# A change to a kernel

A Trainium2 kernel in raw Bass. Each change is traced through the code before it is run; then its result is given, and at the end why.

## The inputs

From the reference program:

~~~python
kernel_name = 'mk_prb_d1_jaxref_r4_e9536c'
_drawn_inputs = setup_inputs
def setup_inputs(seed: int=0):
    np.random.seed(seed)
    _w = jnp.asarray
    def _L0_attn_setup():
        import jax, jax.numpy as jnp
        import numpy as np
        D_MODEL = 256
        N_HEADS = 16
        D_HEAD = D_MODEL // N_HEADS
        B, T = (2, 512)
        EPS = 1e-05
        key = jax.random.key(seed)
        ks = jax.random.split(key, 5)
        s = 1.0 / np.sqrt(D_MODEL)
        return {'x': jax.random.normal(ks[0], (B, T, D_MODEL), dtype=jnp.float32), 'W_q': jax.random.normal(ks[1], (D_MODEL, D_MODEL), dtype=jnp.float32) * s, 'W_k': jax.random.normal(ks[2], (D_MODEL, D_MODEL), dtype=jnp.float32) * s, 'W_v': jax.random.normal(ks[3], (D_MODEL, D_MODEL), dtype=jnp.float32) * s, 'W_o': jax.random.normal(ks[4], (D_MODEL, D_MODEL), dtype=jnp.float32) * s, 'gn_weight': jnp.ones((D_MODEL,), dtype=jnp.float32), 'gn_bias': jnp.zeros((D_MODEL,), dtype=jnp.float32)}
    _L0_attn_in = _L0_attn_setup()
    def _L0_ffn_setup():
        import jax, jax.numpy as jnp
        import numpy as np
        D, H, O, E, TOPK = (256, 1024, 256, 8, 2)
        B, L = (2, 512)
        ROUTE_SCALE = 1.0
        key = jax.random.key(seed)
        ks = jax.random.split(key, 7)
        gb = float(np.sqrt(6.0 / (E + D)))
        return {'x': jax.random.normal(ks[0], (B, L, D), dtype=jnp.float32), 'gate_w': jax.random.uniform(ks[1], (E, D), jnp.float32, -gb, gb), 'gate_b': jnp.zeros((E,), jnp.float32), 'w1': jax.random.normal(ks[2], (E, D, H), jnp.float32) * 0.02, 'b1': jnp.zeros((E, H), jnp.float32), 'w2': jax.random.normal(ks[3], (E, H, O), jnp.float32) * 0.02, 'b2': jnp.zeros((E, O), jnp.float32)}
    _L0_ffn_in = _L0_ffn_setup()
    _d = {'L0_attn_x': _L0_attn_in['x'], 'L0_attn_W_q': _L0_attn_in['W_q'], 'L0_attn_W_k': _L0_attn_in['W_k'], 'L0_attn_W_v': _L0_attn_in['W_v'], 'L0_attn_W_o': _L0_attn_in['W_o'], 'L0_attn_gn_weight': _L0_attn_in['gn_weight'], 'L0_attn_gn_bias': _L0_attn_in['gn_bias'], 'L0_ffn_gate_w': _L0_ffn_in['gate_w'], 'L0_ffn_gate_b': _L0_ffn_in['gate_b'], 'L0_ffn_w1': _L0_ffn_in['w1'], 'L0_ffn_b1': _L0_ffn_in['b1'], 'L0_ffn_w2': _L0_ffn_in['w2'], 'L0_ffn_b2': _L0_ffn_in['b2']}
    _x0 = _d['L0_attn_x']
    _d['L0_attn_x'] = jax.random.normal(jax.random.fold_in(jax.random.key(seed), 1), (4, 1024, 256), dtype=_x0.dtype)
    del _x0
    return _d
def setup_inputs(seed=0):
    import zlib
    import numpy as np
    out = dict(_drawn_inputs(seed))
    spreads = {'L0_attn_gn_weight': (1.0, 0.2),
     'L0_attn_gn_bias': (0.0, 0.1),
     'L0_ffn_gate_b': (0.0, 0.721),
     'L0_ffn_b1': (0.0, 0.474),
     'L0_ffn_b2': (0.0, 0.1)}
    factors = {}
    for name, (base, spread) in spreads.items():
        noise = np.random.default_rng([zlib.crc32(name.encode()), seed]).standard_normal(out[name].shape)
        drawn = base * np.exp(spread * noise) if base else spread * noise
        out[name] = jnp.asarray(drawn.astype(out[name].dtype))
    for name, factor in factors.items():
        out[name] = (out[name] * factor).astype(out[name].dtype)
    return out
~~~

## The kernel

This version passes the check below. Parts that the changes do not touch are left out, as marked.

~~~python
from contextlib import ExitStack
import numpy as np
import concourse.bass as bass
from concourse import mybir
F32 = mybir.dt.float32
FR = mybir.dt.float32r
BF16 = mybir.dt.bfloat16
I32 = mybir.dt.int32
ALU = mybir.AluOpType
ACT = mybir.ActivationFunctionType
AX = mybir.AxisListType.X
P = 128
B, T, D = 4, 1024, 256
KC = D // P
NT = B * T // P
CB = T // P
H, DH = 16, 16
HP = P // DH
HB = 4
NB = H // HB
QH = 2
QR = QH * DH
E, F = 8, 1024
FC = F // P
SLOT = 256
SJ = SLOT // P
# ... lines 27 to 29 left out
GRP = 4
NG = NT // GRP
BIG = 1e30
W = D + 2
PASSES = ((0, 0), (0, 1), (1, 0))
# ... lines 35 to 59 left out
    at, where = 0, {}
# ... lines 61 to 64 left out
def run_steps(eng, first, last, lo, hi, step):
    for i in range(first, lo):
        step(i, i % 2)
    assert lo % 2 == 0 and hi % 2 == 0
    with eng.Fori(lo // 2, hi // 2) as pair:
        step(pair * 2, 0)
        step(pair * 2 + 1, 1)
    for i in range(hi, last):
        step(i, i % 2)
def within(n, count):
    return not isinstance(n, int) or 0 <= n < count
def wait(eng, sem, value):
    if isinstance(value, int) and value <= 0:
        return
    eng.wait_ge(sem, value)
def build(nc, where, x, wq_t, wkv_t, wo_t, gn, gate_t, gate_b, w1, w2, b1, b2, const, out):
# ... lines 81 to 86 left out
    with ExitStack() as ctx:
        def sb(name, shape, dt=F32):
            return ctx.enter_context(nc.sbuf_tensor(name, shape, dt))
        def sem(name):
            return ctx.enter_context(nc.semaphore(name))
        class Arena:
            def __init__(self, name, words, dt):
                self.t, self.words, self.at = sb(name, [P, words], dt), words, 0
            def __call__(self, *dims):
                n = int(np.prod(dims))
                a = self.t[:, self.at:self.at + n]
                self.at += n
                assert self.at <= self.words, (self.at, self.words)
                names = "abcd"[:len(dims)]
                if len(dims) > 1:
                    a = a.rearrange(f"p ({' '.join(names)}) -> p {' '.join(names)}",
                                    **{k: v for k, v in zip(names, dims)})
                return a
        cst = sb("cst", [P, const.shape[1]])
        C = {k: cst[:, a:b] for k, (a, b) in where.items()}
        ident = C["ident"]
        decay = C["decay"].rearrange("p (c i) -> p c i", c=KC)
        xn = sb("xn", [P, NT, D])
        y_t = xn[:].rearrange("p t (c i) -> p t c i", c=KC)
# ... lines 111 to 120 left out
        token_sets = sb("token_sets", [P, 2, P], BF16)
        mask_bf = sb("mask_bf", [P, NT * E], BF16)
# ... lines 123 to 130 stand in the diff
        logit_t = sb("logit_t", [E, 2, GRP * P])
        stats = sb("stats", [P, 2, GRP, 6])
# ... lines 133 to 135 left out
        rt = [ff(NT, E) for _ in range(6)]
        rs = sb("rs", [P, 6, NT])
        slot_expert = sb("slot_expert", [P, NS])
# ... lines 139 to 187 stand in the diff
        sums = ff(NT // 4, 4, D)
        assert NS % 2 == 1
# ... lines 190 to 194 left out
        ps = ctx.enter_context(nc.psum_tensor("ps", [P, 8, 512], F32))
        s = {}
        for name in (
            "consts_in gn_in wq_in wkv_in wo_in small_in w_split_h w_split_l zeroed spare_rows_out "
# ... lines 199 to 206 stand in the diff
            "h_psum h_f h_h h_l ys_psum ys_sum ys_sb pair_slot pairs_out spare out_sb out_done"
        ).split():
# ... lines 209 to 211 left out
        def _(sp):
# ... lines 213 to 244 left out
            sp.wait_ge(s["xt_psum"], 1)
            tokens_stage(2, 0)
            def chunk_step(i, par):
                if within(i + 3, NT):
                    wait(sp, s["xt_psum"], i + 2)
                    tokens_stage(i + 3, 1 - par)
                if within(i + 2, NT):
# ... lines 252 to 263 stand in the diff
                sp.dma_start(w1_raw[par], w1[e].rearrange("a p n -> (a p) n")).then_inc(s[f"w1_in{par}"], 16)
# ... lines 265 to 270 stand in the diff
                             xs_slots[bass.ds(sl, 1)].rearrange("a p d -> (a p) d")).then_inc(s[f"xs_in{par}"], 16)
            def bias_load(sl, par):
                e = expert(sl)
# ... lines 274 to 287 stand in the diff
            sp.wait_ge(s["pairs_out"], 32 * NS)
# ... lines 289 to 294 left out
            sp.wait_ge(s["spare_rows_out"], 16 * NS)
# ... lines 296 to 303 stand in the diff
            for n, dst in enumerate((wq, wkv, wo)):
                pool.wait_ge(s["w_split_h"], n + 1)
                flat = dst[:].rearrange("p s k n -> p s (k n)")
                nc.gpsimd.tensor_tensor(flat[:, 1], w_raw[n], flat[:, 0].bitcast(F32), ALU.subtract).then_inc(s["w_split_l"], 1)
            pool.wait_ge(s["spare_rows_out"], 16 * NS)
            def chunk_scatter(n, par):
                wait(pool, s["fence"], n)
                pool.wait_ge(s[f"rc{par}"], (n - par) * 24 + 48)
                nc.gpsimd.tensor_tensor(fence_out[:, 0:1], eps_col[:], eps_col[:], ALU.add).then_inc(s["fence"], 1)
                for k in range(2):
# ... lines 314 to 340 stand in the diff
                wait(pool, s["fence"], NT + sl)
                nc.gpsimd.tensor_tensor(fence_out[:, 0:1], eps_col[:], eps_col[:], ALU.add).then_inc(s["fence"], 1)
                for j in range(SJ):
# ... lines 344 to 350 stand in the diff
            def ln_std(g, par):
# ... lines 352 to 364 left out
            def step(g, par):
                if within(g + 1, NG):
                    ln_std(g + 1, 1 - par)
                if within(g, NG):
                    ln_copies(g, par)
                if within(g - 1, NG):
                    ln_logit_copy(g - 1, 1 - par)
            def proj_weight_high(n):
                dst, name = ((wq, "wq_in"), (wkv, "wkv_in"), (wo, "wo_in"))[n]
                act.wait_ge(s[name], 16)
                nc.scalar.activation(dst[:].rearrange("p s k n -> p s (k n)")[:, 0], w_raw[n], ACT.Copy).then_inc(s["w_split_h"], 1)
# ... lines 376 to 379 left out
            def w_high(k, sl, par):
                raw, parts_ = ((w1_raw, w1_r), (w2_raw, w2_r))[k]
# ... lines 382 to 444 stand in the diff
                nc.scalar.activation(xs_r[:, 0], ps[:, par, :], ACT.Copy).then_inc(s["xst_h"], 1)
# ... lines 446 to 457 left out
            def slot_step(sl, par):
# ... lines 459 to 465 left out
                hidden_high(sl, FC // 2 - 1)
# ... lines 467 to 478 stand in the diff
            nc.scalar.activation(gn_t[:, 5], gn_t[:, 4], ACT.Sqrt, bias=eps_col[:, 0:1]).then_inc(s["gn_std"], 1)
            run_steps(act, 2, NS, 2, NS - 1, slot_step)
            act.wait_ge(s["gn_ab"], 2)
            act.wait_ge(s["ys_psum"], NS - 1)
            scale = gn_ab[:, 0].rearrange("p b h c -> p (b h) c")
            shift = gn_ab[:, 1].rearrange("p b h c -> p (b h) c")
            def norm_half(hb):
                for c in range(KC):
                    nc.scalar.activation(y_t[:, hb * 4:hb * 4 + 4, c], y_t[:, hb * 4:hb * 4 + 4, c], ACT.Identity,
                                         scale=scale[:, hb:hb + 1, c], bias=shift[:, hb:hb + 1, c]).then_inc(s["yn_f"], 1)
# ... lines 489 to 495 left out
        def _(pe):
            pe.wait_ge(s["consts_in"], 16)
            pe.wait_ge(s["small_in"], 32)
            def parts(out_ap, lhs, rhs, start, stop, **kw):
                for n, (a, b) in enumerate(PASSES):
                    last = pe.matmul(out_ap, lhs(a), rhs(b), start=start and n == 0, stop=stop and n == 2, **kw)
                return last
# ... lines 503 to 528 left out
            for g in range(NG + 2):
# ... lines 530 to 536 stand in the diff
            def key_value_projection(n, par):
                pe.wait_ge(s["xt_h"], n + 1)
                pe.wait_ge(s["xt_l"], n + 1)
                for m, (a, b) in enumerate(PASSES):
                    for k in range(KC):
                        last = pe.matmul(ps[:, 4, :], xt[:, par, a, k * P:(k + 1) * P], wkv[:, b, k, :],
# ... lines 543 to 635 stand in the diff
            pe.wait_ge(s["w_split_l"], 3)
            key_value_projection(0, 0)
            query_projection(0, 0)
# ... lines 639 to 658 stand in the diff
                pe.wait_ge(s["xst_h"], sl + 1)
                pe.wait_ge(s["xst_l"], sl + 1)
                for hp in range(FC // 2):
                    wait(pe, s["h_f"], (sl - 1) * (FC // 2) + hp + 1 if not isinstance(sl, int) or sl else 0)
                    for o in range(2):
                        for m, (a, b) in enumerate(PASSES):
                            for k in range(KC):
                                at = k * F + (2 * hp + o) * P
# ... lines 667 to 670 left out
            def layer2(sl, par):
# ... lines 672 to 674 left out
                for hc in range(FC):
                    if hc % 2 == 0:
                        pe.wait_ge(s["h_l"], sl * (FC // 2) + hc // 2 + 1)
                    for j in range(SJ):
                        at = hc * SLOT + j * P
# ... lines 680 to 682 left out
            def slot_step(sl, par):
                layer1(sl, par)
# ... lines 685 to 694 stand in the diff
            pe.wait_ge(s["ys_sb"], 1)
            pe.matmul(ps[:, 6, 0:2 * B * KC], C["group_mean"], gn_t[:, 0:2].rearrange("p a b c -> p (a b c)"),
# ... lines 697 to 699 left out
            pe.wait_ge(s["xst_l"], NS)
            pe.wait_ge(s["h_f"], NS * (FC // 2))
# ... lines 702 to 714 left out
        def _(dve):
# ... lines 716 to 752 left out
            def chained(ins):
                count[0] += 1
                ins.then_inc(s["dve_route"], 1)
                dve.wait_ge(s["dve_route"], count[0])
# ... lines 757 to 768 left out
            by_expert = rest.rearrange("p t e -> p (t e)").rearrange("p (e t) -> p e t", e=E)
# ... lines 770 to 774 left out
                V.tensor_tensor(shifted, logits[:], over_e(peak), ALU.subtract).then_inc(s["route"], 1)
# ... lines 776 to 783 left out
            def gate_values():
                chained(V.tensor_copy(pair_info[:, :, :, 0], C["token_no"].unsqueeze(2).to_broadcast([P, NT, 2])))
                dve.wait_ge(s["route_exp"], 1)
# ... lines 787 to 789 left out
                for k, onehot in enumerate((first, second)):
                    chained(V.tensor_tensor(tmp, probs, onehot, ALU.mult))
                    chained(V.tensor_reduce(pair_info[:, :, k, 1], tmp, AX, ALU.add))
# ... lines 793 to 799 stand in the diff
                last_t = upto[:, :, NT - 1]
# ... lines 801 to 809 left out
                chained(V.scalar_tensor_tensor(base, base, float(SLOT), before, ALU.mult, ALU.subtract))
# ... lines 811 to 817 stand in the diff
                    chained(V.tensor_reduce(rs[:, 4 + k], tmp, AX, ALU.add))
                    V.tensor_copy(rows2[:, :, k], rs[:, 4 + k]).then_inc(s["rows_done"], 1)
            def experts_of_slots():
# ... lines 821 to 823 left out
                chained(V.tensor_scalar(slot_expert[:], slot_expert[:], float(E - 1), None, ALU.min))
# ... lines 825 to 857 stand in the diff
                dve.wait_ge(s["u_psum"], m + 1)
                dve.wait_ge(s["st_f"], m + 1)
# ... lines 860 to 909 stand in the diff
            second_expert()
# ... lines 911 to 925 stand in the diff
                dve.wait_ge(s["xst_h"], sl + 1)
                wait(dve, s["h_psum"], FC // 2 * sl)
                V.tensor_tensor(xs_r[:, 1], ps[:, par, :], xs_r[:, 0].bitcast(F32), ALU.subtract).then_inc(s["xst_l"], 1)
# ... lines 929 to 943 left out
                V.tensor_copy(pair_slot[:, par], xs[:, par, :, D]).then_inc(s["pair_slot"], 1)
# ... lines 945 to 950 left out
            def slot_step(sl, par):
# ... lines 952 to 955 left out
                for hp in range(FC // 2):
# ... lines 957 to 959 left out
                    V.tensor_tensor(h_r[:, 1, cols], h_f[hp], h_r[:, 0, cols].bitcast(F32), ALU.subtract).then_inc(s["h_l"], 1)
                    if hp == 1:
                        pair_copy(sl, par)
# ... lines 963 to 974 stand in the diff
            gn_count = [0]
# ... lines 976 to 1050 left out
~~~

## The check

Each version is built for the chip and then run in the instruction-level simulator with its race detector on. The run must end, and the outputs must be finite and agree with the reference within bounds. A version can fail by a data race, a semaphore race, a deadlock, NaN or inf, wrong values, a read of memory that it has not written, or a refusal by the build. The simulator fills memory that was never written with NaN and refuses most reads of bytes that still belong to an earlier tile.

## Change 1, to the kernel above

~~~diff
--- before.py
+++ after.py
@@ -123,8 +123,8 @@
         eps_col = sb("eps_col", [P, 1])
         fence_out = sb("fence_out", [P, 1])
         spare_rows = sb("spare_rows", [P, SJ, W])
-        fr = Arena("arena_r", 22016, FR)
-        ff = Arena("arena_f", 12352, F32)
+        fr = Arena("arena_r", 21504, FR)
+        ff = Arena("arena_f", 12864, F32)
         w_raw = [ff(KC * cols) for cols in (D, 2 * D, D)]
         x_grp = ff(2, GRP, D)
         x_grp_t = ff(2, KC, GRP * P)
@@ -139,49 +139,44 @@
         re = sb("re", [P, 6, E])
         rk = sb("rk", [P, E, NK])
         rse = ff(NS, E)
+        after_route = ff.at
         ff.at = 0
         x_chunk = [sb(f"x_chunk{i}", [P, D]) for i in range(2)]
         pair_chunk = [sb(f"pair_chunk{i}", [P, 2, W]) for i in range(2)]
         row_chunk = [sb(f"row_chunk{i}", [P, 2], I32) for i in range(2)]
+        xt = fr(2, 2, KC * P)
+        early = 2 * KC * F + 2 * SJ * W + 2 * (FC + D + SJ)
+        assert ff.at <= after_route
+        ff.at = early
+        s_f = ff(NB, HB * P)
+        assert ff.at <= after_route
+        ff.at = after_route
         kq_f = ff(2, 2 * D)
-        v_f = ff(2, D)
-        s_f = ff(NB, HB * P)
-        y_f = ff(2, D)
+        v_pad = ff(2, H * 2 * DH)
+        kq_t = ff(2, 2, KC * P)
+        q_diag = ff(2, KC, QH * P)
         state_f = ff(KC, P)
         state_t = ff(KC, P)
-        xt = fr(2, 2, KC * P)
-        v_wide = fr(2, NB, HB * P)
-        diag_at = fr.at
-        q_diag = fr(2, 2, KC, QH * P)
-        fr.at = diag_at + 2 * KC * F
-        kq_t = fr(2, 2, 2, KC * P)
-        k_r = fr(2, 2, D)
-        fr.at = diag_at + 4 * KC * F
-        s_r = fr(2, 2, NB, HB * P)
-        state_r = fr(2, KC * P)
-        def v_part(par, part, g0=0, groups=NB):
-            return bass.AP(v_wide.tensor, v_wide[:, par, g0, part * DH:part * DH + 1].offset,
-                           [list(v_wide.ap[0]), [HB * P, groups], [P + 2 * DH, HB], [1, DH]])
+        def v_own(par, c=None):
+            pairs = H // QH if c is None else HP // QH
+            return bass.AP(v_pad.tensor, v_pad[:, par, (c or 0) * HP * 2 * DH:(c or 0) * HP * 2 * DH + 1].offset,
+                           [list(v_pad.ap[0]), [QH * 2 * DH, pairs], [3 * DH, QH], [1, DH]])
         y_stats = sb("y_stats", [P, KC, NT, 6])
-        after_f = ff.at
+        ff.at = 0
+        w1_raw, w2_raw = [ff(KC * F)], [ff(FC * D)]
         xs = ff(2, SJ, W)
         b1_slot = ff(2, FC)
         b2_slot = ff(2, D)
         gate_slot = ff(2, SJ)
-        raw_at = ff.at
-        w1_raw, w2_raw = [ff(KC * F), None], [ff(FC * D), None]
-        w2_raw[1] = ff(FC * D)
-        pair_slot = sb("pair_slot", [P, 2, SJ], I32)
-        ff.at = 0
-        w1_raw[1] = ff(KC * F)
+        assert ff.at == early
+        w1_raw.append(ff(KC * F))
+        w2_raw.append(ff(FC * D))
         h_f = [ff(2 * SLOT), ff(2 * SLOT)] + [pair_chunk[i][:].rearrange("p k w -> p (k w)")[:, 0:2 * SLOT] for i in range(2)]
         ys = ff(SJ * D)
-        assert ff.at <= after_f
+        pair_slot = sb("pair_slot", [P, 2, SJ], I32)
         fr.at = 0
         xs_r = fr(2, KC * SLOT)
         h_r = fr(2, FC * SLOT)
-        assert fr.at <= diag_at
-        fr.at = diag_at
         w1_r, w2_r = [fr(2, KC * F), None], [fr(2, FC * D), None]
         w1_r[1], w2_r[1] = fr(2, KC * F), fr(2, FC * D)
         ff.at = 0
@@ -199,8 +194,8 @@
             "x_in0 x_in1 x_in2 x_in3 x_in4 x_in5 x_in6 x_in7 "
             "ln_stats ln_var ln_std ln_rstd ln_xg ln_t_psum ln_t_sb ln_logit_psum ln_logit_t ln_back_psum ln_logit ln_xn "
             "route dve_route route_exp route_mask route_psum rows_done route_done tables_done "
-            "xc0 xc1 rc0 rc1 xt_psum xt_h xt_l kv_psum q_psum k_f k_h k_l v_f v_h v_l q_f kqt_psum kqt_h kqt_l q_diag "
-            "s_psum s_f s_h s_l_pool s_l_dve y_psum across_done u_psum st_t st_f st_h st_l y_f yt_psum y_t y_stats "
+            "xc0 xc1 rc0 rc1 xt_psum xt_h xt_l kv_psum q_psum k_f q_f v kt_psum qt_psum k_t q_t q_diag "
+            "s_psum s_f y_psum across_done u_psum st_t st_f y_t y_stats "
             "fence scat0 scat1 r_zero "
             "gn_chain gn_avg_psum gn_var gn_std gn_ab yn_f yn_h yn_l o_psum sums_x sums_in0 sums_in1 sums_in2 sums_in3 sums_in4 sums_in5 sums_in6 sums_in7 "
             "xs_in0 xs_in1 bias_in0 bias_in1 w1_in0 w1_in1 w2_in0 w2_in1 w1_h w1_l w2_h w2_l xst_psum xst_h xst_l "
@@ -252,12 +247,9 @@
                     wait(sp, s[f"scat{par}"], (i - par) * 16 + 32)
                     pairs_stage(i + 2, par)
             run_steps(sp, 0, NT, 4, 28, chunk_step)
-            sp.wait_ge(s["route_done"], 1)
-            for par in range(2):
-                sp.wait_ge(s[f"scat{par}"], 16 * NT)
             def expert(sl):
                 return bass.ds(sp.value_load(expert_of[0:1, bass.ds(sl, 1)], min_val=0, max_val=E - 1), 1)
-            def slot_load(sl, par):
+            def weights_load(sl, par):
                 e = expert(sl)
                 wait(sp, s["w1_h"], sl - 1)
                 wait(sp, s["w1_l"], sl - 1)
@@ -265,6 +257,7 @@
                 wait(sp, s["w2_h"], sl - 1)
                 wait(sp, s["w2_l"], sl - 1)
                 sp.dma_start(w2_raw[par], w2[e].rearrange("a p n -> (a p) n")).then_inc(s[f"w2_in{par}"], 16)
+            def rows_load(sl, par):
                 wait(sp, s["xst_psum"], sl - 1)
                 wait(sp, s["pair_slot"], sl - 1)
                 sp.dma_start(xs[:, par].rearrange("p j d -> p (j d)"),
@@ -274,14 +267,19 @@
                 wait(sp, s["ys_sb"], sl - 1)
                 sp.dma_start(b1_slot[:, par], b1[e].rearrange("a p n -> (a p) n")).then_inc(s[f"bias_in{par}"], 16)
                 sp.dma_start(b2_slot[:, par], b2[e].to_broadcast([P, D])).then_inc(s[f"bias_in{par}"], 16)
-            slot_load(0, 0)
+            sp.wait_ge(s["route_done"], 1)
+            weights_load(0, 0)
+            for par in range(2):
+                sp.wait_ge(s[f"scat{par}"], 16 * NT)
+            rows_load(0, 0)
             bias_load(0, 0)
-            sp.wait_ge(s["s_l_pool"], NB // 2 * NT)
-            sp.wait_ge(s["s_l_dve"], NB // 2 * NT)
-            slot_load(1, 1)
+            sp.wait_ge(s["y_psum"], NT)
+            weights_load(1, 1)
+            rows_load(1, 1)
             def slot_step(sl, par):
                 if within(sl + 2, NS):
-                    slot_load(sl + 2, par)
+                    weights_load(sl + 2, par)
+                    rows_load(sl + 2, par)
                 if within(sl + 1, NS):
                     bias_load(sl + 1, 1 - par)
             run_steps(sp, 0, NS, 2, NS - 3, slot_step)
@@ -296,8 +294,7 @@
         @block.gpsimd
         def _(pool):
             nc.gpsimd.memset(spare_rows[:], 0.0).then_inc(s["zeroed"], 1)
-            nc.gpsimd.memset(state_r.bitcast(F32), 0.0).then_inc(s["r_zero"], 1)
-            nc.gpsimd.memset(v_wide.bitcast(F32), 0.0).then_inc(s["r_zero"], 1)
+            nc.gpsimd.memset(v_pad, 0.0).then_inc(s["r_zero"], 1)
             pool.wait_ge(s["consts_in"], 16)
             pool.wait_ge(s["zeroed"], 1)
             nc.gpsimd.tensor_copy(spare_rows[:, :, D:D + 1], C["spare_no"].unsqueeze(2)).then_inc(s["spare"], 1)
@@ -314,27 +311,7 @@
                     nc.gpsimd.indirect_dma_start(
                         xs_rows, bass.IndirectOffsetOnAxis(ap=row_chunk[par][:, k:k + 1], axis=0),
                         pair_chunk[par][:, k, :], None).then_inc(s[f"scat{par}"], 16)
-            def score_low(i, par, g):
-                pool.wait_ge(s["s_h"], NB * i + g + 1)
-                wait(pool, s["y_psum"], i - 1)
-                nc.gpsimd.tensor_tensor(s_r[:, par, 1, g], s_f[:, g],
-                                        s_r[:, par, 0, g].bitcast(F32), ALU.subtract).then_inc(s["s_l_pool"], 1)
-            def step(i, par):
-                n, np_ = i + 1, 1 - par
-                if within(i, NT):
-                    score_low(i, par, 0)
-                if within(i, NT):
-                    score_low(i, par, 2)
-                if within(i - 1, NT):
-                    pool.wait_ge(s["st_h"], i)
-                    nc.gpsimd.tensor_tensor(state_r[:, 1], state_f.rearrange("p c i -> p (c i)"),
-                                            state_r[:, 0].bitcast(F32), ALU.subtract).then_inc(s["st_l"], 1)
-                if within(i + 2, NT):
-                    chunk_scatter(i + 2, par)
-                if within(n, NT):
-                    pool.wait_ge(s["k_h"], n + 1)
-                    nc.gpsimd.tensor_tensor(k_r[:, np_, 1], kq_f[:, np_, 0:D], k_r[:, np_, 0].bitcast(F32), ALU.subtract).then_inc(s["k_l"], 1)
-            run_steps(pool, -2, NT, 4, 28, step)
+            run_steps(pool, 0, NT, 4, 28, chunk_scatter)
             def rows_scatter(sl, par):
                 pool.wait_ge(s["ys_sb"], sl + 1)
                 pool.wait_ge(s["sums_x"], 16)
@@ -344,7 +321,6 @@
                     nc.gpsimd.indirect_dma_start(
                         sum_rows, bass.IndirectOffsetOnAxis(ap=pair_slot[:, par, j:j + 1], axis=0),
                         ys[:, j * D:(j + 1) * D], None, compute_op=ALU.add).then_inc(s["pairs_out"], 16)
-            step(NT, NT % 2)
             run_steps(pool, 0, NS, 2, NS - 1, rows_scatter)
         @block.scalar
         def _(act):
@@ -382,63 +358,56 @@
                 act.wait_ge(s[f"w{k + 1}_in{par}"], (sl - par) * 8 + 16)
                 wait(act, s["ys_psum"] if k else s["h_psum"], sl - 1 if k else FC // 2 * (sl - 1))
                 nc.scalar.activation(parts_[par][:, 0], raw[par], ACT.Copy).then_inc(s[f"w{k + 1}_h"], 1)
-            def score_high(i, par, g):
-                act.wait_ge(s["s_f"], NB * i + g + 1)
-                wait(act, s["y_psum"], i - 1)
-                nc.scalar.activation(s_r[:, par, 0, g], s_f[:, g], ACT.Copy).then_inc(s["s_h"], 1)
+            def tokens_high(n, par):
+                act.wait_ge(s["xt_psum"], n + 1)
+                wait(act, s["kv_psum"], n - 1)
+                wait(act, s["q_psum"], n - 1)
+                nc.scalar.activation(xt[:, par, 0], ps[:, 4, 0:D], ACT.Copy).then_inc(s["xt_h"], 1)
+            def values(n, par):
+                act.wait_ge(s["k_f"], n + 1)
+                wait(act, s["u_psum"], n - 1)
+                wait(act, s["y_psum"], n - 1)
+                nc.scalar.activation(v_own(par), ps[:, 4, D:2 * D].rearrange("p (g o d) -> p g o d", o=QH, d=DH), ACT.Copy).then_inc(s["v"], 1)
+            def keys_back(n, par):
+                act.wait_ge(s["kt_psum"], n + 1)
+                wait(act, s["s_psum"], NB * (n - 1))
+                nc.scalar.activation(kq_t[:, par, 0], ps[:, 6, 0:D], ACT.Copy).then_inc(s["k_t"], 1)
+            def queries_back(n, par):
+                act.wait_ge(s["qt_psum"], n + 1)
+                wait(act, s["across_done"], n - 1)
+                nc.scalar.activation(kq_t[:, par, 1], ps[:, 5, D:2 * D], ACT.Copy).then_inc(s["q_t"], 1)
+            def diagonal_queries(n, par):
+                act.wait_ge(s["qt_psum"], n + 1)
+                wait(act, s["s_psum"], NB * (n - 1))
+                for o in range(QH):
+                    nc.scalar.activation(q_diag[:, par, :, o * P:(o + 1) * P], ps[:, 5, D:2 * D].rearrange("p (c i) -> p c i", c=KC),
+                                         ACT.Copy, scale=C["own_head"][:, o:o + 1]).then_inc(s["q_diag"], 1)
+            def output_back(n, par):
+                act.wait_ge(s["y_psum"], n + 1)
+                act.wait_ge(s[f"rc{par}"], (n - par) * 24 + 48)
+                nc.scalar.activation(y_t[:, bass.ds(n, 1)].rearrange("p a c i -> p (a c i)"), ps[:, 7, 0:D], ACT.Copy).then_inc(s["y_t"], 1)
             def chunk(i, par):
-                n, np_ = i + 1, 1 - par
+                if within(i - 1, NT):
+                    output_back(i - 1, 1 - par)
                 if within(i, NT):
-                    score_high(i, par, 0)
-                if within(n, NT):
-                    act.wait_ge(s["kqt_psum"], n + 1)
-                    wait(act, s["across_done"], n - 1)
-                    nc.scalar.activation(kq_t[:, np_, :, 0], ps[:, 5, :].rearrange("p (w n) -> p w n", w=2), ACT.Copy).then_inc(s["kqt_h"], 1)
+                    queries_back(i, par)
+                if within(i + 1, NT):
+                    values(i + 1, 1 - par)
+                if within(i + 1, NT):
+                    keys_back(i + 1, 1 - par)
+                if within(i + 1, NT):
+                    diagonal_queries(i + 1, 1 - par)
                 if within(i + 2, NT):
-                    m = i + 2
-                    act.wait_ge(s["xt_psum"], m + 1)
-                    wait(act, s["q_psum"], m - 1)
-                    nc.scalar.activation(xt[:, par, 0], ps[:, 4, 0:256], ACT.Copy).then_inc(s["xt_h"], 1)
-                if isinstance(i, int) and i == -2:
-                    act.wait_ge(s["r_zero"], 2)
-                    act.wait_ge(s["route"], 1)
-                    nc.scalar.activation(rt[2], rt[1], ACT.Exp).then_inc(s["route_exp"], 1)
-                if within(i, NT):
-                    score_high(i, par, 1)
-                if within(i, NT):
-                    score_high(i, par, 2)
-                if within(n, NT):
-                    act.wait_ge(s["kqt_l"], n + 1)
-                    wait(act, s["s_psum"], NB * (n - 1))
-                    for o in range(QH):
-                        nc.scalar.activation(q_diag[:, np_, :, :, o * P:(o + 1) * P], kq_t[:, np_, 1].rearrange("p s (c i) -> p s c i", c=KC),
-                                             ACT.Copy, scale=C["own_head"][:, o:o + 1]).then_inc(s["q_diag"], 1)
-                if within(i - 1, NT):
-                    act.wait_ge(s["st_f"], i + 1)
-                    act.wait_ge(s["across_done"], i)
-                    nc.scalar.activation(state_r[:, 0], state_f.rearrange("p c i -> p (c i)"), ACT.Copy).then_inc(s["st_h"], 1)
-                if within(i, NT):
-                    score_high(i, par, 3)
-                if isinstance(i, int) and i == NT - 1:
-                    w_high(0, 0, 0)
-                if within(i - 2, NT):
-                    m = i - 2
-                    act.wait_ge(s["yt_psum"], m + 1)
-                    nc.scalar.activation(y_t[:, bass.ds(m, 1)].rearrange("p a c i -> p (a c i)"), ps[:, 6, 0:256], ACT.Copy).then_inc(s["y_t"], 1)
-                if within(n, NT):
-                    act.wait_ge(s["v_f"], n + 1)
-                    wait(act, s["y_psum"], n - 1)
-                    nc.scalar.activation(v_part(np_, 0), v_f[:, np_].rearrange("p (g h d) -> p g h d", g=NB, h=HB), ACT.Copy).then_inc(s["v_h"], 1)
-                if within(n, NT):
-                    act.wait_ge(s["k_f"], n + 1)
-                    wait(act, s["u_psum"], n - 1)
-                    nc.scalar.activation(k_r[:, np_, 0], kq_f[:, np_, 0:D], ACT.Copy).then_inc(s["k_h"], 1)
-                if within(i + 2, NT):
-                    m = i + 2
-                    act.wait_ge(s["k_f"], m + 1)
-                    wait(act, s["v_l"], m - 1)
-                    nc.scalar.activation(v_f[:, par], ps[:, 4, D:2 * D], ACT.Copy).then_inc(s["v_f"], 1)
-            run_steps(act, -2, NT, 4, 28, chunk)
+                    tokens_high(i + 2, par)
+            chunk(-2, 0)
+            act.wait_ge(s["route"], 1)
+            nc.scalar.activation(rt[2], rt[1], ACT.Exp).then_inc(s["route_exp"], 1)
+            act.wait_ge(s["r_zero"], 1)
+            chunk(-1, 1)
+            run_steps(act, 0, NT, 4, 28, chunk)
+            w_high(0, 0, 0)
+            w_high(1, 0, 0)
+            chunk(NT, NT % 2)
             def xs_high(sl, par):
                 act.wait_ge(s["xst_psum"], sl + 1)
                 wait(act, s["h_psum"], FC // 2 * sl)
@@ -467,12 +436,7 @@
                 if within(sl + 1, NS):
                     xs_high(sl + 1, 1 - par)
                     w_high(1, sl + 1, 1 - par)
-            act.wait_ge(s["across_done"], NT)
-            w_high(1, 0, 0)
             xs_high(0, 0)
-            chunk(NT, NT % 2)
-            chunk(NT + 1, 1 - NT % 2)
-            act.wait_ge(s["st_l"], NT)
             slot_step(0, 0)
             slot_step(1, 1)
             act.wait_ge(s["gn_var"], 1)
@@ -530,7 +494,7 @@
                 ln_step(g, g % 2)
             def x_transposes(n, par):
                 pe.wait_ge(s[f"xc{par}"], (n - par) * 8 + 16)
-                wait(pe, s["v_f"], n)
+                wait(pe, s["v"], n)
                 for k in range(KC):
                     last = pe.transpose(ps[:, 4, k * P:(k + 1) * P], x_chunk[par][:, k * P:(k + 1) * P], ident)
                 last.then_inc(s["xt_psum"], 1)
@@ -543,93 +507,95 @@
                                          start=(m == 0 and k == 0), stop=(m == 2 and k == KC - 1))
                 last.then_inc(s["kv_psum"], 1)
             def query_projection(n, par):
-                wait(pe, s["kqt_h"], n)
-                wait(pe, s["kqt_l"], n)
+                pe.wait_ge(s["xt_h"], n + 1)
+                pe.wait_ge(s["xt_l"], n + 1)
+                wait(pe, s["q_t"], n)
+                wait(pe, s["q_diag"], QH * n)
                 for m, (a, b) in enumerate(PASSES):
                     for k in range(KC):
                         last = pe.matmul(ps[:, 5, 0:D], xt[:, par, a, k * P:(k + 1) * P], wq[:, b, k, :],
                                          start=(m == 0 and k == 0), stop=(m == 2 and k == KC - 1))
                 last.then_inc(s["q_psum"], 1)
-            def kq_transposes(n, par):
+            def slot_transposes(sl, par):
+                pe.wait_ge(s[f"xs_in{par}"], (sl - par) * 8 + 16)
+                wait(pe, s["xst_h"], sl - 1)
+                wait(pe, s["xst_l"], sl - 1)
+                for k in range(KC):
+                    for j in range(SJ):
+                        last = pe.transpose(ps[:, par, (k * SJ + j) * P:(k * SJ + j + 1) * P], xs[:, par, j, k * P:(k + 1) * P], ident)
+                last.then_inc(s["xst_psum"], 1)
+            def key_transposes(n, par):
                 pe.wait_ge(s["k_f"], n + 1)
+                wait(pe, s["st_t"], n - 1)
+                for c in range(KC):
+                    last = pe.transpose(ps[:, 6, c * P:(c + 1) * P], kq_f[:, par, c * P:(c + 1) * P], ident)
+                last.then_inc(s["kt_psum"], 1)
+            def query_transposes(n, par):
                 pe.wait_ge(s["q_f"], n + 1)
-                for c in range(2 * KC):
-                    last = pe.transpose(ps[:, 5, c * P:(c + 1) * P], kq_f[:, par, c * P:(c + 1) * P], ident)
-                last.then_inc(s["kqt_psum"], 1)
+                for c in range(KC):
+                    last = pe.transpose(ps[:, 5, (KC + c) * P:(KC + c + 1) * P], kq_f[:, par, (KC + c) * P:(KC + c + 1) * P], ident)
+                last.then_inc(s["qt_psum"], 1)
             def scores(n, par):
-                pe.wait_ge(s["kqt_h"], n + 1)
-                pe.wait_ge(s["kqt_l"], n + 1)
+                pe.wait_ge(s["k_t"], n + 1)
                 pe.wait_ge(s["q_diag"], QH * (n + 1))
                 for c in range(KC):
-                    for m, (a, b) in enumerate(PASSES):
-                        for g in range(NB):
-                            rows = slice(g * QR, (g + 1) * QR)
-                            if c == 0 and m == 0:
-                                wait(pe, s["s_f"], NB * (n - 1) + g + 1 if not isinstance(n, int) or n > 0 else 0)
-                            last = pe.matmul(ps[:, g, c * QH * P:(c + 1) * QH * P], kq_t[rows, par, 0, a, c * P:(c + 1) * P],
-                                             q_diag[rows, par, b, c], start=(m == 0), stop=(m == 2))
-                            if c == KC - 1 and m == 2:
-                                last.then_inc(s["s_psum"], 1)
+                    for g in range(NB):
+                        rows = slice(g * QR, (g + 1) * QR)
+                        if c == 0:
+                            wait(pe, s["s_f"], NB * (n - 1) + g + 1 if not isinstance(n, int) or n > 0 else 0)
+                        last = pe.matmul(ps[:, g, c * QH * P:(c + 1) * QH * P], kq_t[rows, par, 0, c * P:(c + 1) * P],
+                                         q_diag[rows, par, c], start=True, stop=True)
+                        if c == KC - 1:
+                            last.then_inc(s["s_psum"], 1)
             def across(n, par):
-                wait(pe, s["st_h"], n)
-                wait(pe, s["st_l"], n)
-                wait(pe, s["y_f"], n)
-                y_bank = ps[:, 7, :].rearrange("p (h s d) -> p h s d", h=H, s=2)
+                pe.wait_ge(s["st_f"], n + 1)
+                pe.wait_ge(s["q_t"], n + 1)
+                wait(pe, s["y_t"], n)
                 for c in range(KC):
-                    heads = y_bank[:, c * HP:(c + 1) * HP]
-                    both = state_r[:, :, c * P:(c + 1) * P].rearrange("p s (h d) -> p h s d", h=HP)
-                    pe.matmul(heads, kq_t[:, par, 1, 0, c * P:(c + 1) * P], both, start=(c == 0), stop=False, skip_group_check=True)
-                    last = pe.matmul(heads[:, :, 0], kq_t[:, par, 1, 1, c * P:(c + 1) * P], state_r[:, 0, c * P:(c + 1) * P],
-                                     start=False, stop=False, skip_group_check=True)
+                    last = pe.matmul(ps[:, 7, c * P:(c + 1) * P], state_f[:, c], kq_t[:, par, 1, c * P:(c + 1) * P],
+                                     start=(c == 0), stop=False, skip_group_check=True)
                 last.then_inc(s["across_done"], 1)
             def inside(n, par):
-                pe.wait_ge(s["s_h"], NB * (n + 1))
-                pe.wait_ge(s["s_l_pool"], 2 * (n + 1))
-                pe.wait_ge(s["s_l_dve"], 2 * (n + 1))
-                for h in range(H):
-                    g, col = h % HP // QH, (h // HP * QH + h % QH) * P
-                    for a in range(2):
-                        last = pe.matmul(ps[:, 7, h // HB * P:(h // HB + 1) * P],
-                                         s_r[:, par, a, g, col:col + P],
-                                         v_wide[:, par, h // HB, h % HB * P:(h % HB + 1) * P], start=False,
-                                         stop=(h == H - 1 and a == 1), skip_group_check=True)
+                pe.wait_ge(s["s_f"], NB * (n + 1))
+                pe.wait_ge(s["v"], n + 1)
+                for c in range(KC):
+                    for o in range(QH):
+                        for g in range(NB):
+                            h = c * HP + g * QH + o
+                            last = pe.matmul(ps[g * QR:(g + 1) * QR, 7, c * P:(c + 1) * P], v_pad[:, par, h * 2 * DH:(h + 1) * 2 * DH],
+                                             s_f[:, g, (c * QH + o) * P:(c * QH + o + 1) * P], start=False,
+                                             stop=(c == KC - 1 and o == QH - 1), skip_group_check=True)
                 last.then_inc(s["y_psum"], 1)
             def state_sums(n, par):
-                pe.wait_ge(s["k_h"], n + 1)
-                pe.wait_ge(s["k_l"], n + 1)
-                pe.wait_ge(s["v_h"], n + 1)
-                pe.wait_ge(s["v_l"], n + 1)
-                wait(pe, s["y_t"], n - 1)
+                pe.wait_ge(s["k_f"], n + 1)
+                pe.wait_ge(s["v"], n + 1)
+                pe.wait_ge(s["k_t"], min(n + 2, NT) if isinstance(n, int) else n + 2)
                 for c in range(KC):
-                    last = parts(ps[:, 6, 256 + c * P:256 + (c + 1) * P], lambda a: k_r[:, par, a, c * P:(c + 1) * P],
-                                 lambda b: v_part(par, b, c * HP // HB, HP // HB), c == 0, c == KC - 1, skip_group_check=True)
+                    last = pe.matmul(ps[:, 6, 256 + c * P:256 + (c + 1) * P], kq_f[:, par, c * P:(c + 1) * P], v_own(par, c),
+                                     start=(c == 0), stop=(c == KC - 1), skip_group_check=True)
                 last.then_inc(s["u_psum"], 1)
-            def y_transposes(n, par):
-                pe.wait_ge(s["y_f"], n + 1)
-                wait(pe, s["y_t"], n)
-                pe.wait_ge(s["st_t"], min(n + 2, NT) if isinstance(n, int) else n + 2)
-                for c in range(KC):
-                    last = pe.transpose(ps[:, 6, c * P:(c + 1) * P], y_f[:, par, c * P:(c + 1) * P], ident)
-                last.then_inc(s["yt_psum"], 1)
             def chunk(i, par):
+                if within(i + 1, NT):
+                    query_projection(i + 1, 1 - par)
+                if within(i + 1, NT):
+                    key_transposes(i + 1, 1 - par)
                 if within(i, NT):
-                    scores(i, par)
-                if within(i - 1, NT):
-                    state_sums(i - 1, 1 - par)
-                if within(i + 1, NT):
-                    kq_transposes(i + 1, 1 - par)
+                    across(i, par)
                 if within(i + 2, NT):
                     x_transposes(i + 2, par)
-                if within(i - 1, NT):
-                    inside(i - 1, 1 - par)
+                if within(i + 1, NT):
+                    query_transposes(i + 1, 1 - par)
+                if within(i, NT - 1):
+                    state_sums(i, par)
+                if isinstance(i, int) and i == NT - 1:
+                    pe.wait_ge(s["s_f"], NT * NB)
+                    slot_transposes(0, 0)
+                if within(i, NT):
+                    inside(i, par)
+                if within(i + 1, NT):
+                    scores(i + 1, 1 - par)
                 if within(i + 2, NT):
                     key_value_projection(i + 2, par)
-                if within(i + 2, NT):
-                    query_projection(i + 2, par)
-                if within(i - 2, NT):
-                    y_transposes(i - 2, par)
-                if within(i, NT):
-                    across(i, par)
             pe.wait_ge(s["ln_logit"], NG)
             x_transposes(0, 0)
             pe.wait_ge(s["w_split_h"], 3)
@@ -639,20 +605,15 @@
             pe.wait_ge(s["route_mask"], 1)
             pe.wait_ge(s["tables_done"], 3)
             for k in range(2):
-                last = pe.matmul(ps[:, 6 + k, 0:NT * E], token_sets[:, k], mask_bf[:], start=True, stop=True)
+                last = pe.matmul(ps[:, 1 + k, 0:NT * E], token_sets[:, k], mask_bf[:], start=True, stop=True)
             last.then_inc(s["route_psum"], 1)
-            chunk(-1, 1)
+            key_transposes(0, 0)
+            x_transposes(1, 1)
+            query_transposes(0, 0)
             pe.wait_ge(s["rows_done"], 2)
-            pe.wait_ge(s["r_zero"], 2)
+            scores(0, 0)
+            key_value_projection(1, 1)
             run_steps(pe, 0, NT, 4, 28, chunk)
-            def slot_transposes(sl, par):
-                pe.wait_ge(s[f"xs_in{par}"], (sl - par) * 8 + 16)
-                wait(pe, s["xst_h"], sl - 1)
-                wait(pe, s["xst_l"], sl - 1)
-                for k in range(KC):
-                    for j in range(SJ):
-                        last = pe.transpose(ps[:, par, (k * SJ + j) * P:(k * SJ + j + 1) * P], xs[:, par, j, k * P:(k + 1) * P], ident)
-                last.then_inc(s["xst_psum"], 1)
             def layer1(sl, par):
                 pe.wait_ge(s["w1_h"], sl + 1)
                 pe.wait_ge(s["w1_l"], sl + 1)
@@ -685,10 +646,6 @@
                 if within(sl + 1, NS):
                     slot_transposes(sl + 1, 1 - par)
                 layer2(sl, par)
-            pe.wait_ge(s["s_f"], NT * NB)
-            slot_transposes(0, 0)
-            chunk(NT, NT % 2)
-            chunk(NT + 1, 1 - NT % 2)
             slot_step(0, 0)
             slot_step(1, 1)
             pe.wait_ge(s["gn_chain"], 4)
@@ -793,7 +750,7 @@
             def slots_of_experts():
                 dve.wait_ge(s["route_psum"], 1)
                 dve.wait_ge(s["route_exp"], 1)
-                chained(V.tensor_copy(by_expert, ps[:, 6, 0:NT * E].rearrange("p (t e) -> p e t", t=NT)))
+                chained(V.tensor_copy(by_expert, ps[:, 1, 0:NT * E].rearrange("p (t e) -> p e t", t=NT)))
                 chained(V.memset(tmp, 1.0))
                 chained(V.tensor_tensor_scan(upto.rearrange("p e t -> p (e t)"), tmp.rearrange("p t e -> p (t e)"),
                                              by_expert.rearrange("p e t -> p (e t)"), 0.0, ALU.mult, ALU.add))
@@ -811,7 +768,7 @@
             def rows_of_tokens():
                 chained(V.tensor_tensor(upto, upto, by_expert, ALU.subtract))
                 chained(V.tensor_tensor(upto, upto, base.unsqueeze(2).to_broadcast([P, E, NT]), ALU.add))
-                chained(V.tensor_tensor(rest, ps[:, 7, 0:NT * E].rearrange("p (t e) -> p t e", t=NT),
+                chained(V.tensor_tensor(rest, ps[:, 2, 0:NT * E].rearrange("p (t e) -> p t e", t=NT),
                                         upto.rearrange("p e t -> p t e"), ALU.add))
                 for k, onehot in enumerate((first, second)):
                     chained(V.tensor_tensor(tmp, rest, onehot, ALU.mult))
@@ -825,33 +782,21 @@
                 V.tensor_copy(expert_of[:], slot_expert[:]).then_inc(s["route_done"], 1)
             def tokens_low(m, par):
                 dve.wait_ge(s["xt_h"], m + 1)
+                wait(dve, s["kv_psum"], m - 1)
                 wait(dve, s["q_psum"], m - 1)
                 V.tensor_tensor(xt[:, par, 1], ps[:, 4, 0:256], xt[:, par, 0].bitcast(F32), ALU.subtract).then_inc(s["xt_l"], 1)
             def keys(m, par):
                 dve.wait_ge(s["kv_psum"], m + 1)
-                wait(dve, s["k_l"], m - 1)
-                wait(dve, s["kqt_psum"], m - 1)
+                wait(dve, s["u_psum"], m - 1)
+                wait(dve, s["kt_psum"], m - 1)
                 V.tensor_tensor(kq_f[:, par, 0:D], ps[:, 4, 0:D], C["tab_k"], ALU.mult).then_inc(s["k_f"], 1)
             def queries(m, par):
                 dve.wait_ge(s["q_psum"], m + 1)
+                wait(dve, s["qt_psum"], m - 1)
                 V.tensor_tensor(kq_f[:, par, D:2 * D], ps[:, 5, 0:D], C["tab_q"], ALU.mult).then_inc(s["q_f"], 1)
-            def transposed_low(n, par):
-                dve.wait_ge(s["kqt_h"], n + 1)
-                wait(dve, s["across_done"], n - 1)
-                V.tensor_tensor(kq_t[:, par, :, 1], ps[:, 5, :].rearrange("p (w n) -> p w n", w=2),
-                                kq_t[:, par, :, 0].bitcast(F32), ALU.subtract).then_inc(s["kqt_l"], 1)
-            def values_low(n, par):
-                dve.wait_ge(s["v_h"], n + 1)
-                V.tensor_tensor(v_part(par, 1), v_f[:, par].rearrange("p (g h d) -> p g h d", g=NB, h=HB),
-                                v_part(par, 0).bitcast(F32), ALU.subtract).then_inc(s["v_l"], 1)
-            def score_low(i, par, g):
-                dve.wait_ge(s["s_h"], NB * i + g + 1)
-                wait(dve, s["y_psum"], i - 1)
-                V.tensor_tensor(s_r[:, par, 1, g], s_f[:, g], s_r[:, par, 0, g].bitcast(F32), ALU.subtract).then_inc(s["s_l_dve"], 1)
             def masked_scores(i, g):
                 dve.wait_ge(s["s_psum"], NB * i + g + 1)
-                low = s["s_l_pool"] if g % 2 == 0 else s["s_l_dve"]
-                wait(dve, low, 2 * (i - 1) + g // 2 + 1 if not isinstance(i, int) or i > 0 else 0)
+                wait(dve, s["y_psum"], i)
                 V.tensor_tensor(s_f[:, g].rearrange("p (h i) -> p h i", h=HB), ps[:, g, :].rearrange("p (h i) -> p h i", h=HB),
                                 C["causal"].unsqueeze(1).to_broadcast([P, HB, P]), ALU.mult).then_inc(s["s_f"], 1)
             def state_sum(m):
@@ -860,50 +805,34 @@
                 V.tensor_tensor(state_t, ps[:, 6, 256:512].rearrange("p (c i) -> p c i", c=KC), state_f, ALU.add).then_inc(s["st_t"], 1)
             def new_state(m):
                 dve.wait_ge(s["st_t"], m + 1)
-                wait(dve, s["st_h"], m)
-                wait(dve, s["st_l"], m)
+                dve.wait_ge(s["across_done"], m + 1)
                 V.scalar_tensor_tensor(state_f, state_t, C["keep"][:, bass.ds(m + 1, 1)], decay, ALU.mult, ALU.mult).then_inc(s["st_f"], 1)
             def output_stats(m):
                 dve.wait_ge(s["y_t"], m + 1)
                 for c in range(KC):
                     V.bn_stats(y_stats[:, c, bass.ds(m, 1)].rearrange("p a k -> p (a k)"),
                                y_t[:, bass.ds(m, 1), c].rearrange("p a i -> p (a i)")).then_inc(s["y_stats"], 1)
-            def output_sum(m, par):
-                dve.wait_ge(s["y_psum"], m + 1)
-                wait(dve, s["yt_psum"], m - 1)
-                V.tensor_reduce(y_f[:, par].rearrange("p (h d) -> p h d", h=H),
-                                ps[:, 7, :].rearrange("p (h s d) -> p h d s", h=H, s=2), AX, ALU.add).then_inc(s["y_f"], 1)
             def chunk(i, par):
+                if within(i - 2, NT):
+                    output_stats(i - 2)
+                if within(i - 1, NT - 1):
+                    state_sum(i - 1)
+                if within(i + 1, NT):
+                    tokens_low(i + 1, 1 - par)
+                if within(i - 1, NT - 1):
+                    new_state(i - 1)
                 if within(i, NT):
                     masked_scores(i, 0)
                 if within(i, NT):
                     masked_scores(i, 1)
-                if within(i - 1, NT):
-                    state_sum(i - 1)
+                if within(i + 1, NT):
+                    keys(i + 1, 1 - par)
                 if within(i, NT):
                     masked_scores(i, 2)
                 if within(i + 1, NT):
-                    transposed_low(i + 1, 1 - par)
-                if within(i - 1, NT):
-                    new_state(i - 1)
-                if within(i + 2, NT):
-                    tokens_low(i + 2, par)
+                    queries(i + 1, 1 - par)
                 if within(i, NT):
                     masked_scores(i, 3)
-                if within(i - 3, NT):
-                    output_stats(i - 3)
-                if within(i - 1, NT):
-                    output_sum(i - 1, 1 - par)
-                if within(i + 2, NT):
-                    keys(i + 2, par)
-                if within(i, NT):
-                    score_low(i, par, 1)
-                if within(i, NT):
-                    score_low(i, par, 3)
-                if within(i + 2, NT):
-                    queries(i + 2, par)
-                if within(i + 1, NT):
-                    values_low(i + 1, 1 - par)
             shifted_logits()
             tokens_low(0, 0)
             first_expert()
@@ -911,15 +840,9 @@
             keys(0, 0)
             queries(0, 0)
             slots_of_experts()
-            transposed_low(0, 0)
             gate_values()
-            tokens_low(1, 1)
             rows_of_tokens()
-            values_low(0, 0)
-            keys(1, 1)
-            queries(1, 1)
             experts_of_slots()
-            dve.wait_ge(s["ln_xn"], NG)
             V.memset(state_f, 0.0).then_inc(s["st_f"], 1)
             run_steps(dve, 0, NT, 4, 28, chunk)
             def xs_low(sl, par):
@@ -963,12 +886,10 @@
                 if within(sl + 1, NS):
                     xs_low(sl + 1, 1 - par)
                     w2_low(sl + 1, 1 - par)
+            chunk(NT, NT % 2)
+            chunk(NT + 1, 1 - NT % 2)
             w1_low(0, 0)
             xs_low(0, 0)
-            chunk(NT, NT % 2)
-            chunk(NT + 1, 1 - NT % 2)
-            chunk(NT + 2, NT % 2)
-            dve.wait_ge(s["u_psum"], NT)
             w2_low(0, 0)
             slot_step(0, 0)
             slot_step(1, 1)
~~~

### Trace

1. Hunks in order.
   - Arenas: fr 22016→21504 words, ff 12352→12864.
   - Layout: `s_f` sits at `early`; `kq_f, v_pad, kq_t, q_diag, state_f, state_t` follow `after_route`; raw slot-weight buffers start at 0.
   - Semaphores: the low/high split names go; `v, kt_psum, qt_psum, k_t, q_t` arrive.
   - SP: `slot_load` is split in two, with a new wait on `y_psum`.
   - Pool: one memset in place of two, and only `chunk_scatter` remains in the chunk loop.
   - ACT, PE, DVE: chunk pipelines rewritten; y is produced transposed in bank 7; route counts move to banks 1 and 2; tails are reordered.

2. Does fr fit? xt is 2·2·256=1024 words. The second layout is xs_r 1024, h_r 4096 (5120), then four weight buffers of 4096: 21504, exact. The old layout, xt+v_wide=5120, plus 16384, plus state_r 512, gives 22016, so nothing hidden precedes xt in fr. The sum of both arenas is unchanged at 34368 words.

3. ff: `early` = 4096+1032+532 = 5660; w1_raw+w2_raw+xs+biases also give 5660, so the assert holds. Visible pre-route buffers: w_raw 2048, x_grp 2048, x_grp_t 2048, rt 1536, rse 8·NS (312 with NS=39, inferred from 8192/256+7): 7992. Adding 1024·4+512 gives 12600 under 12864. Lines 133–135 are unseen, so this total carries 264 words of room and no more.

4. `s_f` spans 5660–7708, over the x_grp_t tail and rt. Who still uses those? PE reads x_grp_t in the LN stage, before `pe.wait_ge(s["ln_logit"], NG)`; masked_scores waits for `s_psum`, later on PE. rt is read by DVE, by chained operations ahead, and by the Exp, which DVE awaits through `route_exp`. The removed `ln_xn` wait stood before the memset of state_f; state_f now lies past `after_route`.

5. Raw weights over old data. `weights_load(0,0)` writes 0–4096 (w_raw, x_grp). SP has waited for xt_psum≥30, after PE's `w_split_l` wait, and for route_done. The xn copies feed the pair loads SP already issued; the line guarding them is unseen. `sp.wait_ge(s["y_psum"], NT)` comes after inside(31), their last reader, since matmuls complete in order.

6. Head arithmetic. v_own places pair p, parity o at 64p+48o = 32h+16o, in the 32-column block of head h. The other half stays zero from the Pool memset, which ACT awaits by `r_zero`≥1. inside writes partitions 32g..32g+31, h=8c+2g+o, with s_f column block c·2+o; scores wrote that block from q_diag parity o. The channels come out as c·128+32g+16o+d. Correct. Output start partitions 0/32/64/96 are the column tiles the Trainium skill allows. All new operand pairs are F32 against F32.

7. Written bits, bank 7: across c=0 has start and clears all four quadrants; c=1 overwrites clear columns; inside adds with start=False. This is the zero region rule of the Trainium skill's PSUM page. Bank 6: state_sums c=0 clears bits after `k_t` has taken the transposed keys; c=1 overwrites. Scores use start per column half with no later accumulation.

8. Prologue run. PE: x_transposes(0), projections, route counts, key_transposes(0) (k_f≥1), x_transposes(1) (v≥1), query_transposes(0) (q_f≥1), rows_done≥2, scores(0). ACT: xt_h 1, Exp, values(0), keys_back(0), diagonal_queries(0), tokens_high(1). DVE: xt_l 1, experts, k_f, q_f, then the route. kv_projection(1) needs xt_l≥2: DVE chunk(0) gives it before masked_scores(0). No cycle.

   Could scores(0) overwrite route counts in banks 1 and 2? `rows_done` follows both DVE reads.

9. Middle trip i=10.
   - q_projection(11) needs q_t≥11, q_diag≥22: ACT chunk 10 gives queries_back(10), chunk 9 the rest.
   - key_transposes(11) needs st_t≥10: state_sum(9), first in DVE chunk 10.
   - across(10): st_f≥11 from new_state(9), y_t≥10 from output_back(9).
   - x_transposes(12): v≥12 from values(11), needing k_f≥12, u_psum≥10, y_psum≥10, all earlier.
   - state_sums(10): k_t≥12 from keys_back(11).
   - inside(10): s_f≥44; DVE passes queries(11) first, whose q_psum is issued.
   - scores(11): q_diag≥24 after qt_psum 12.
   - kv_projection(12): xt_l≥13 from DVE chunk 11, after state_sum(10), already fed.

   The cycle closes on nothing.

10. Bank conflicts. Bank 4: transposes wait `v`; values wait `k_f`; tokens_low waits xt_h. Bank 5: query_transposes wait q_f, the next projection waits q_t and q_diag. Bank 6: transposes wait st_t, sums wait k_t, so ACT and DVE never read together. Bank 7: across waits y_t.

11. Double buffers. kq_f: keys(m) waits u_psum≥m−1 and kt_psum≥m−1, covering chunk m−2. v_pad: u_psum and y_psum≥n−1. kq_t: s_psum 4(n−1), across_done n−1. q_diag: s_psum. state_t is overwritten only after st_f≥m+1, state_f only after across_done≥m+1.

12. y_t shares xn. Does output_back overwrite tokens still being loaded? `act.wait_ge(s[f"rc{par}"], (n - par) * 24 + 48)` gives 48 for n=0 and 96 for n=2; the next pair load on that parity waits for the scatter, so only its own loads reach the value.

13. Last trips. u_psum ends at 31; the old DVE wait for NT is removed and values(31) asks for 30. PE chunk 31 waits s_f≥128 and xs_in0, fed by SP after scat 512 each; Pool's scatters need attention output of earlier chunks only, so inside(31) is reached. ACT w_high needs w1_in0, also independent of chunk 31. output_back(31) gives y_t 32, then DVE chunk(33), then w1_low and xs_low. layer1 waits w1_l, so no expert matmul meets the bank 7 read. xs_r over xt starts after slot_transposes(0), behind all projections. h_f and ys over v_pad, kq_t and q_diag are written after layer1's first `h_psum`.

14. Weighing: no printed line gives a fault. Riskiest is w1_raw[1] on `s_f`, closed by `sp.wait_ge(s["y_psum"], NT)`; next is y_t over xn, closed by the rc wait. Unseen LN lines and the hidden ff words leave a remainder of doubt. The forecast is that the version passes.

Verdict before the run: it passes the check (chance of passing: 77 in 100).

### Result

The version passed the check. It also gave the right result on a Trainium2 chip.

## Why change 1 passed

A near version deadlocked:

~~~text
DeadlockException: Deadlock detected!
simulate(): machine quiescent with 13 timeline(s) still parked — deadlock:
  Core 0: PE waits for DVE, DVE waits for PE.
  The program has branches, so an instruction said to be still to come may never run.
  Core 0: PE is stuck at I-1595 (Matmult, kernel.py:531): st_t (Sem160) is 0 and must be >= 1. DVE I-3428 (TensorTensor, kernel.py:805) would add 1, but comes 1 instruction after I-3427, where DVE is stuck; 8 more instructions would add to it.
[cut]
~~~

From that version to this one:

~~~diff
--- before.py
+++ after.py
@@ -527,5 +527,5 @@
             def key_transposes(n, par):
                 pe.wait_ge(s["k_f"], n + 1)
-                wait(pe, s["st_t"], min(n, NT - 1) if isinstance(n, int) else n)
+                wait(pe, s["st_t"], n - 1)
                 for c in range(KC):
                     last = pe.transpose(ps[:, 6, c * P:(c + 1) * P], kq_f[:, par, c * P:(c + 1) * P], ident)
~~~

The narrowest place is bank 6, shared by the key transposes and the state sums. In PE chunk i, `key_transposes(i + 1, 1 - par)` is issued before `state_sums(i, par)`. So only `state_sum` up to i−1 can have run, and `st_t` can be at most i.

`wait(pe, s["st_t"], n - 1)` with n = i+1 asks for exactly i. At i=0 it asks for 0 and is skipped; at i=10 it asks for 10, which `state_sum(9)` gives.

It is also strong enough. It shows that DVE has read the last sums PE wrote, those of chunk n−2, before bank 6 is rewritten. The sums of n−1 come later on PE.

The near version asked `min(n, NT - 1)`, so 1 at n=1. Its message has PE at a Matmult with `st_t` 0 needing 1, and DVE one instruction before the `TensorTensor` that adds it. The message says that DVE waits for PE, and of the two waits in `state_sum` PE feeds only `u_psum` ≥ 1, which only `state_sums(0)` gives, behind the stuck PE instruction. The rule comes from the code: the engine that must produce a value later in its own order cannot wait for its consequence first.

The trace in hindsight. The forecast was right. Step 9 decided it: it put `key_transposes(11)` at `st_t` ≥ 10 and met it from `state_sum(9)`, before `state_sums(10)`. Step 10 named the same wait as bank 6's guard.

Step 9 has one false detail: "first in DVE chunk 10". `output_stats(8)` comes first; it needs `y_t` ≥ 9, which `output_back(8)` gives in ACT chunk 9, so the cycle still stays open. Step 4 is incomplete: by the counts of step 3 `rse` starts at 7680, so `s_f`, which ends at 7708, also covers its first 28 words, and the step does not ask who still uses them.

The loop's first trip, where the near version stuck, was not run by hand: n=1 asks for 0.

Steps 3 and 5 rested on left-out lines (the hidden ff words, the guard on the xn copies); the pass settles those doubts for the check, and the chip gave the right result.

To carry over. When a software pipeline is reordered so that two producers on one engine share a PSUM bank, compare each wait's value with how many times its producer chain can have run by that point in the waiting engine's own order, at the first trip as well as a middle one.
